# A change to a kernel

A Trainium2 kernel in raw Bass. Each change is traced through the code before it is run; then its result is given, and at the end why.

## The inputs

From the reference program:

~~~python
kernel_name = 'mk_gnn_resnorm_d4_gnn_r32_f2e241'
~~~

The reference program's inputs, by name, type and shape:

~~~text
x: float32 [3125, 128]
src: int32 [100000]
dst: int32 [100000]
L0_gnn_W: float32 [128, 128]
L0_gnn_b: float32 [128]
L0_gnn_a: float32 []
L1_gnn_W1_l: float32 [128, 128]
L1_gnn_b1: float32 [128]
L1_gnn_W1_r: float32 [128, 128]
L1_gnn_W2_l: float32 [128, 128]
L1_gnn_b2: float32 [128]
L1_gnn_W2_r: float32 [128, 128]
L2_gnn_weight: float32 [4, 128, 128]
L2_gnn_w_ih: float32 [384, 128]
L2_gnn_w_hh: float32 [384, 128]
L2_gnn_b_ih: float32 [384]
L2_gnn_b_hh: float32 [384]
L3_gnn_ctx: float32 [1, 64]
L3_gnn_W1: float32 [128, 128]
L3_gnn_b1: float32 [128]
L3_gnn_W2: float32 [128, 128]
L3_gnn_b2: float32 [128]
L3_gnn_Wg: float32 [64, 128]
L3_gnn_bg: float32 [128]
L3_gnn_Wb: float32 [64, 128]
~~~

## The kernel

This version passes the check below. Parts that the changes do not touch are left out, as marked.

~~~python
from contextlib import ExitStack
import concourse.bass as bass
from concourse import mybir
F32 = mybir.dt.float32
F16 = mybir.dt.float16
BF16 = mybir.dt.bfloat16
I32 = mybir.dt.int32
ALU = mybir.AluOpType
ACT = mybir.ActivationFunctionType
AX = mybir.AxisListType
D = 128
P = 125
N = 3125
NC = N // P
E = 100000
EC = E // P
W = 20
WC = NC * W
NWIN = -(-N // W)
LASTW = N - (NWIN - 1) * W
K = 4
RING = 2
# ... lines 23 to 25 left out
BIG = 1024.0
HALF = 0.5
ROUND = 12582912.0
# ... lines 29 to 34 stand in the diff
def build(nc, x_d, src_d, dst_d, w0_d, b0_d, a_d, w1l_d, b1_d, w1r_d, w2l_d, b2_d, w2r_d,
          gw_d, wih_d, whh_d, bih_d, bhh_d, ctx_d, w31_d, b31_d, w32_d, b32_d, wg_d, bg_d, wb_d, out_d):
    cm_s = nc.dram_tensor("chunk_bounds", [2, EC], F32, kind="Internal").ap()
    tab_s = nc.dram_tensor("window_table", [WP * 8], I32, kind="Internal").ap()
    wt_s = nc.dram_tensor("weights_turned", [4, D, D], F32, kind="Internal").ap()
    whh_s = nc.dram_tensor("whh_turned", [D, 3 * D], F32, kind="Internal").ap()
    wc_s = nc.dram_tensor("gate_weights", [4, D, 3 * D], F32, kind="Internal").ap()
    rows_s = nc.dram_tensor("gate_rows", [2, D], F32, kind="Internal").ap()
    x2_s = nc.dram_tensor("x2", [N, D], F32, kind="Internal").ap()
# ... lines 44 to 51 stand in the diff
            assert off % 4 == 0 and off + count * size <= ARENA, (off, count)
            words = -(-count * size // 4)
            v = arena[0:parts, off // 4:off // 4 + words]
            return (v if dt == F32 else v.bitcast(dt))[:, 0:count]
        O_XT, O_PA, O_PB, O_AG = 0, 12512, 31712, 44512
# ... lines 57 to 69 stand in the diff
        T = at(O_W + 1536, CPB * D, F32, P).rearrange("p (c f) -> p c f", f=D)
        WCG = at(O_W, 3 * D)
        WHH = at(O_W + 1536, 3 * D)
        O_P3 = O_PA + 12800
        GR = at(O_XS, CPB * P)
        GZ = at(O_U, CPB * P)
        GT = at(O_P3, CPB * P)
        NX = at(O_P3 + 2000, CPB * P)
        Y = at(O_P3 + 4000, CPB * D, F32, P).rearrange("p (c f) -> p c f", f=D)
        ident = at(O_ID, D)
# ... lines 80 to 86 stand in the diff
        mv = small["mv"][0:P].rearrange("p (c t) -> p c t", t=2)
# ... lines 88 to 94 stand in the diff
        LR = at(8832, RING * K * 128, F16, P)
        MR = at(10880, RING * K * WC, F16, P)
        KR = at(26880, RING * K, F16, P)
        WT = at(26896, NWIN, F32, P)
        ZZ = at(27524, 128, F16, P)
# ... lines 100 to 114 left out
        WR = at(O_AG, 14 * D)
        TW = at(0, 14 * D)
        WCT = at(10880, 12 * D)
        row = at(51680, 4 * D, F32, 1)
# ... lines 119 to 135 stand in the diff
            return P * b * CPB, P * chunks_of(b)
        plan = {}
        total = {}
        def event(name, key, inc=1):
            total[name] = total.get(name, 0) + inc
            plan[(name,) + key] = total[name]
        for s, (kind, pin, pout) in enumerate(STAGES):
            if kind != "prep":
                event("stage_w", (s,), 16 * {"gcn0": 2, "sage1": 3, "sage2": 3, "gru": 2, "gru_last": 2, "gcn1": 2, "gcn2": 3}[kind])
# ... lines 145 to 151 stand in the diff
                if kind != "prep":
                    own += ["agg_done", "ag_ready", "dense_done"]
                if kind in ("gcn0", "sage1", "sage2", "gcn1", "gcn2"):
                    own += ["dense_free", "u_ready"]
# ... lines 156 to 167 left out
                if kind in ("gcn0", "sage2", "gru_last", "gcn2"):
                    own += ["var_ready", "sd_ready"]
                if pout is not None:
                    own += ["parts_done"]
                for n in own:
                    event(n, k)
                if kind == "sage2":
                    event("x2_stored", k, 16)
                if kind == "gcn2":
                    event("out_stored", k, 16)
        def val(name, s, b=None):
            return plan[(name, s) if b is None else (name, s, b)]
        def before(name, s, b):
            keys = [(name, t, c) for t in range(s + 1) for c in range(NB) if (t, c) < (s, b)]
            for k in reversed(keys):
# ... lines 183 to 189 stand in the diff
                sp.dma_start(WR[:, k * D:(k + 1) * D], w).then_inc(S["weights_in"], 16)
            sp.dma_start(WR[:, 4 * D:7 * D].rearrange("p (g i) -> p g i", g=3),
                         wih_d.rearrange("(g p) i -> p g i", p=D)).then_inc(S["weights_in"], 16)
            sp.dma_start(WR[:, 7 * D:10 * D].rearrange("p (g i) -> p g i", g=3),
                         whh_d.rearrange("(g p) i -> p g i", p=D)).then_inc(S["weights_in"], 16)
            sp.dma_start(WR[:, 10 * D:14 * D].rearrange("p (l i) -> p l i", l=4),
                         gw_d.rearrange("l p i -> p l i")).then_inc(S["weights_in"], 16)
# ... lines 197 to 202 stand in the diff
            sp.dma_start(gb[:, 0:3], bih_d.rearrange("(g p) -> p g", p=D), allow_slow_non_contiguous=True).then_inc(S["weights_in"], 16)
            sp.dma_start(gb[:, 3:6], bhh_d.rearrange("(g p) -> p g", p=D), allow_slow_non_contiguous=True).then_inc(S["weights_in"], 16)
            sp.dma_start(ab, a_d.rearrange("(a b) -> a b", a=1).to_broadcast([P, 1])).then_inc(S["weights_in"], 16)
            sp.wait_ge(S["turned_kept"], 4)
            sp.dma_start(wt_s.rearrange("k p i -> p k i"),
                         TW[:, 0:4 * D].rearrange("p (k i) -> p k i", k=4)).then_inc(S["wc_kept"], 16)
            sp.dma_start(whh_s, TW[:, 7 * D:10 * D]).then_inc(S["wc_kept"], 16)
            sp.wait_ge(S["wc_done"], 4)
            sp.dma_start(wc_s.rearrange("l p i -> p l i"),
                         WCT.rearrange("p (l i) -> p l i", l=4)).then_inc(S["wc_kept"], 16)
            sp.wait_ge(S["wc_kept"], 48)
            sp.dma_start(ei, src_d.rearrange("(p f) -> p f", p=EP)).then_inc(S["sources_in"], 16)
            sp.wait_ge(S["rows_done"], 1)
            sp.dma_start(rows_s, row[:, 2 * D:4 * D]).then_inc(S["rows_kept"], 16)
            sp.wait_ge(S["dve_step"], step_at["bounds"])
            sp.dma_start(cm_s.rearrange("t (p j) -> p t j", p=EP),
# ... lines 219 to 232 stand in the diff
            for s, (kind, pin, pout) in enumerate(STAGES):
                if kind != "prep":
                    v = before("dense_done", s, 0)
# ... lines 236 to 238 left out
                    if v:
                        sp.wait_ge(S["parts_done"], v)
# ... lines 241 to 253 left out
                if kind == "gcn1":
                    sp.dma_start(WA, w31_d).then_inc(q, 16)
                    sp.dma_start(BB, b31_d.rearrange("(a k) -> a k", a=1).to_broadcast([P, D])).then_inc(q, 16)
                if kind == "gcn2":
                    sp.dma_start(WA, w32_d).then_inc(q, 16)
                    sp.dma_start(WB[0:P], rows_s[0:1, :].to_broadcast([P, D])).then_inc(q, 16)
                    sp.dma_start(BB, rows_s[1:2, :].to_broadcast([P, D])).then_inc(q, 16)
# ... lines 261 to 276 stand in the diff
                        if kind == "gru_last" and b == 0:
                            sp.wait_ge(S["x2_stored"], total["x2_stored"])
                        to = Y if kind == "gru_last" else RX
                        frm = x2v if kind == "gru_last" else xv
# ... lines 281 to 290 stand in the diff
            pool.memset(ident, 0.0).then_inc(S["consts"], 1)
            pool.wait_ge(S["consts"], 1)
            pool.affine_select(out=ident, in_=ident, compare_op=ALU.not_equal, fill=1.0, base=0,
                               pattern=[[-1, D]], channel_multiplier=1).then_inc(S["consts"], 1)
            pool.iota(WT, [[W * NC, NWIN]], base=0, channel_multiplier=0,
# ... lines 296 to 301 stand in the diff
            pool.memset(KEY[:, EC:ECP], -1.0).then_inc(S["consts"], 1)
            pool.wait_ge(S["rows_mm"], 1)
            pool.memset(LO[:, EC:ECP], -1.0).then_inc(S["consts"], 1)
            pool.wait_ge(S["keys_turned"], 4)
            pool.wait_ge(S["dve_step"], step_at["bounds"])
            pool.iota(CI, [[1, EC]], base=0, channel_multiplier=0,
# ... lines 308 to 314 stand in the diff
            made = {}
            def step(ins, name=None):
                if name is None:
                    n[0] += 1
                    ins.then_inc(S["dve_step"], 1)
                    dve.wait_ge(S["dve_step"], n[0])
                else:
                    made[name] = made.get(name, 0) + 1
                    ins.then_inc(S[name], 1)
                    dve.wait_ge(S[name], made[name])
            dve.wait_ge(S["edges_in"], 16)
# ... lines 326 to 331 left out
            step(dve.tensor_reduce(CM[:, EJ:2 * EJ], dwv, AX.X, ALU.min))
            step(dve.scalar_tensor_tensor(df, dw, float(WC - W), df, ALU.mult, ALU.add))
            step(dve.tensor_copy(dw, df))
            assert n[0] == step_at["bounds"]
# ... lines 336 to 341 stand in the diff
            step(dve.tensor_scalar(eh, eh, ROUND, None, ALU.add))
            step(dve.tensor_scalar(eh, eh, ROUND, None, ALU.subtract))
            step(dve.scalar_tensor_tensor(es, eh, -float(P), ef, ALU.mult, ALU.add))
            step(dve.scalar_tensor_tensor(dw, eh, float(W), dw, ALU.mult, ALU.add))
# ... lines 346 to 348 left out
            dve.tensor_tensor(row[:, 3 * D:4 * D], row[:, 3 * D:4 * D], ps[7][0:1, D:2 * D],
                              ALU.add).then_inc(S["rows_done"], 1)
            for g in range(4):
# ... lines 352 to 354 left out
                if g == 2:
                    dve.wait_ge(S["rows_mm"], 1)
                if g == 0:
# ... lines 358 to 364 stand in the diff
            for q in range(2):
                step(dve.tensor_scalar(TMP, CI, -1.0, BIG, ALU.mult, ALU.add))
                step(dve.scalar_tensor_tensor(TMP, CB[:, 0:EC], WID[:, q:q + 1], TMP, ALU.is_ge, ALU.mult))
                step(dve.tensor_reduce(WM[:, q:q + 1], TMP, AX.X, ALU.max))
# ... lines 369 to 376 left out
            step(dve.tensor_scalar(WM[:, 4:6], WM[:, 4:6], ROUND, None, ALU.add))
            step(dve.tensor_scalar(WM[:, 4:6], WM[:, 4:6], ROUND, None, ALU.subtract))
            dve.tensor_scalar(WM[:, 4:6], WM[:, 4:6], 1.0, None, ALU.max)
            step(dve.memset(TBI, 0))
# ... lines 381 to 386 stand in the diff
            dve.reg_mov(done, 0)
            regs = [dve.alloc_register("dve_first"), dve.alloc_register("dve_count")]
            with dve.Fori(0, NWIN) as w:
                dve.load(regs, TAB[0:1, bass.ds(w * 4, 2)])
                dve.reg_mov(chunk, regs[0])
                count = dve.snap(regs[1], min_val=1, max_val=EC // K)
                with dve.Fori(0, count) as _i:
                    c = dve.snap(chunk, min_val=0, max_val=EC - 1)
                    t = dve.snap(done, min_val=0, max_val=1 << 20)
                    slot = t & (RING - 1)
                    dve.wait_ge(S["hot_free"], t + 1)
                    rel = KR[:, bass.ds(slot * K, K)]
                    dve.tensor_scalar(rel, KEY[:, bass.ds(c, K)], WT[:, bass.ds(w, 1)], HALF,
                                      ALU.subtract, ALU.mult).then_inc(S["key_rel"], 1)
                    dve.tensor_tensor(LR[:, bass.ds(slot * (K * 128), P * K)].rearrange("p (a b) -> p a b", b=K),
                                      iotax[:, 0:P, :],
                                      LO[:, bass.ds(c, K)].rearrange("p (a b) -> p a b", a=1).broadcast_to([P, P, K]),
                                      ALU.is_equal).then_inc(S["hot_ready"], 1)
                    dve.wait_ge(S["key_rel"], t + 1)
                    dve.tensor_tensor(MR[:, bass.ds(slot * (K * WC), WC * K)].rearrange("p (a b) -> p a b", b=K),
                                      iotax,
                                      rel.rearrange("p (a b) -> p a b", a=1).broadcast_to([P, WC, K]),
                                      ALU.is_equal).then_inc(S["hot_ready"], 1)
                    dve.reg_add(done, done, 1)
                    dve.reg_add(chunk, chunk, K)
            dve.wait_ge(S["deg_mm"], 1)
            deg = ps[7][0:P, 0:NC]
            step(dve.tensor_scalar(s1, deg, 1.0, None, ALU.max))
# ... lines 415 to 421 stand in the diff
            def evac(s, b):
                kind = STAGES[s][0]
                if kind not in ("gcn0", "gcn1", "gcn2"):
                    return
                o_, m = cols(b)
                wait("agg_done", val("agg_done", s, b))
# ... lines 428 to 434 stand in the diff
            def each(m, fn, name=None):
                for j in range(m):
                    ins = fn(j)
                step(ins, name)
            def norm(s, b, v, m, name=None):
                each(m, lambda j: dve.bn_stats(st[:, j, :], v[:, j, :]))
                each(m, lambda j: dve.bn_aggr(mv[:, j, :], st[:, j, :]))
                step(dve.tensor_scalar(rs[:, 0:m], mv[:, 0:m, 1], EPS, None, ALU.add), "var_ready")
                wait("sd_ready", val("sd_ready", s, b))
# ... lines 444 to 478 stand in the diff
                    wait("dense_done", val("dense_done", s, b))
                if kind in ("gcn0", "gcn1"):
                    each(m, lambda j: dve.scalar_tensor_tensor(u[:, j, :], d0[:, j, :], own(dinv, j), BB,
                                                               ALU.mult, ALU.add), "dense_free")
                if kind == "gcn0":
                    step(dve.tensor_scalar(t, u, 0.0, ab[:, 0:1], ALU.min, ALU.mult))
                    step(dve.scalar_tensor_tensor(u, u, 0.0, t, ALU.max, ALU.add))
                    wait("rx_in", val("rx_in", s, b))
                    step(dve.tensor_tensor(u, u, RX[:, 0:m, :], ALU.add), "rx_free")
                    norm(s, b, u, m, "u_ready")
                    split2(u, cs, pout)
                if kind in ("sage1", "sage2"):
                    step(dve.tensor_tensor(u, d1, bb, ALU.add))
                    each(m, lambda j: dve.scalar_tensor_tensor(u[:, j, :], d0[:, j, :], own(s1, j), u[:, j, :],
# ... lines 493 to 513 stand in the diff
                    norm(s, b, u, m, "u_ready")
                if kind.startswith("gru"):
                    o_, q = cols(b)
                    r, z, g_, nx = GR[:, 0:q], GZ[:, 0:q], GT[:, 0:q], NX[:, 0:q]
                    wait("r_ready", val("r_ready", s, b))
                    step(dve.scalar_tensor_tensor(r, ps[5][:, 0:q], gb[:, 5:6], r, ALU.add, ALU.mult))
                    wait("z_ready", val("z_ready", s, b))
                    step(dve.tensor_tensor(r, r, ps[4][:, 0:q], ALU.add), "pre_n")
                    wait("n_ready", val("n_ready", s, b))
                    step(dve.tensor_tensor(g_, XT[:, o_:o_ + q], r, ALU.subtract))
                    step(dve.tensor_tensor(g_, g_, z, ALU.mult))
                    wait("tn_done", before("tn_done", s, b))
                    wait("nx_copied", before("nx_copied", s, b))
                    step(dve.tensor_tensor(nx, r, g_, ALU.add), "nx_ready")
                    wait("tn_done", val("tn_done", s, b))
# ... lines 529 to 531 left out
                    else:
                        wait("rx_in", val("rx_in", s, b))
                        y = Y[:, 0:m, :]
                        step(dve.scalar_tensor_tensor(y, y, 2.0, tn, ALU.mult, ALU.add), "tn_free")
                        norm(s, b, y, m)
                        each(m, lambda j: dve.tensor_scalar(y[:, j, :], y[:, j, :], own(dinv, j), None, ALU.mult), "u_ready")
                        split2(y, cs, pout)
            for s in range(NS):
# ... lines 540 to 544 left out
                for b in range(NB):
                    if b + 1 < NB:
                        evac(s, b + 1)
# ... lines 548 to 554 stand in the diff
                    i = pe.transpose(ps[g][:, (k % 4) * D:(k % 4 + 1) * D], WR[:, k * D:(k + 1) * D], ident)
                i.then_inc(S["weights_turned"], 1)
            pe.matmul(ps[7][0:1, 0:D], ctxc, WGB[:, 0:D], start=True, stop=True)
            pe.matmul(ps[7][0:1, D:2 * D], ctxc, WGB[:, D:2 * D], start=True, stop=True).then_inc(S["rows_mm"], 1)
            pe.wait_ge(S["turned_kept"], 4)
            for l in range(4):
                pe.matmul(ps[l][:, 0:3 * D], TW[:, (10 + l) * D:(11 + l) * D], TW[:, 4 * D:7 * D],
                          start=True, stop=True).then_inc(S["wc_mm"], 1)
            for g in range(4):
                if g == 0:
                    pe.wait_ge(S["dve_step"], step_at["keyd"])
# ... lines 566 to 572 left out
            pe.wait_ge(S["tab_back"], 16)
            pe.wait_ge(S["wc_done"], 4)
            done = pe.alloc_register("pe_steps_done")
            pe.reg_mov(done, 0)
            pe.sem_inc(S["hot_free"], RING)
            regs = [pe.alloc_register("pe_first"), pe.alloc_register("pe_count")]
            def window(w, bank):
# ... lines 580 to 608 stand in the diff
                    pe.wait_ge(S[name], v)
# ... lines 610 to 622 stand in the diff
                                      stop=k == NC - 1 and q == len(pin) - 1)
                i.then_inc(S["agg_done"], 1)
            def dense(s, b):
                kind = STAGES[s][0]
                o_, m = cols(b)
                if b == 0:
                    wait("stage_w", val("stage_w", s))
                wait("ag_ready", val("ag_ready", s, b))
                wait("dense_free", before("dense_free", s, b))
                wait("pre_n", before("pre_n", s, b))
                if kind.startswith("gru"):
                    xt = XT[:, o_:o_ + m]
                    if STAGES[s - 1][0] == "gru":
                        wait("nx_copied", val("nx_copied", s - 1, b))
                    else:
                        wait("xt_ready", val("xt_ready", s - 1, b))
# ... lines 639 to 643 left out
                else:
                    if kind.startswith("sage"):
                        wait("xs_ready", val("xs_ready", s, b))
# ... lines 647 to 651 left out
            def turn(s, b):
                kind = STAGES[s][0]
                if kind.startswith("gru"):
                    wait("nx_ready", val("nx_ready", s, b))
                    prev = (s, b - 1) if b else (s - 1, NB - 1)
                    if STAGES[prev[0]][0] == "gru":
                        wait("parts_done", val("parts_done", *prev))
                    elif b:
                        wait("tn_free", val("tn_free", *prev))
                    for j in range(chunks_of(b)):
                        i = pe.transpose(ps[6][0:P, j * D:(j + 1) * D], NX[:, j * P:(j + 1) * P], ident)
                    i.then_inc(S["tn_done"], 1)
# ... lines 664 to 684 stand in the diff
                act.wait_ge(S["weights_turned"], g + 1)
                m = (4 if g < 3 else 2) * D
                act.activation(TW[:, 4 * g * D:4 * g * D + m], ps[g][:, 0:m], ACT.Copy).then_inc(S["turned_kept"], 1)
            for l in range(4):
                act.wait_ge(S["wc_mm"], l + 1)
                act.activation(WCT[:, 3 * D * l:3 * D * (l + 1)], ps[l][:, 0:3 * D], ACT.Copy).then_inc(S["wc_done"], 1)
            act.wait_ge(S["gate_pre"], 1)
            act.activation(row[:, 2 * D:3 * D], row[:, 2 * D:3 * D], ACT.Sigmoid).then_inc(S["gate_done"], 1)
# ... lines 693 to 706 stand in the diff
            def evac(s, b):
                kind = STAGES[s][0]
                if kind not in ("sage1", "sage2", "gru", "gru_last"):
                    return
                o_, m = cols(b)
                wait("dense_done", before("dense_done", s, b))
                if kind.startswith("sage"):
                    if b == 0:
                        wait("rx_free", total["rx_free"])
                    wait("xt_ready", val("xt_ready", s - 1, b))
# ... lines 717 to 723 stand in the diff
                    o_, m = cols(b)
                    wait("tf_done", val("tf_done", s, b))
                    act.activation(XT[:, o_:o_ + m], ps[7][:, 0:m], ACT.Copy).then_inc(S["xt_ready"], 1)
            def gates(s, b):
                kind = STAGES[s][0]
                o_, q = cols(b)
                m = chunks_of(b)
                if kind.startswith("gru"):
                    wait("dense_done", val("dense_done", s, b))
                    wait("x2_stored", total["x2_stored"])
                    wait("tf_done", before("tf_done", 4, 0))
                    wait("parts_done", before("parts_done", 4, 0))
                    wait("nx_ready", before("nx_ready", s, b))
                    act.activation(GR[:, 0:q], ps[2][:, 0:q], ACT.Sigmoid, bias=gb[:, 0:1]).then_inc(S["r_ready"], 1)
                    act.activation(GZ[:, 0:q], ps[3][:, 0:q], ACT.Sigmoid, bias=gb[:, 1:2]).then_inc(S["z_ready"], 1)
                    wait("pre_n", val("pre_n", s, b))
                    act.activation(GR[:, 0:q], GR[:, 0:q], ACT.Tanh, bias=gb[:, 2:3]).then_inc(S["n_ready"], 1)
                if kind == "gru":
                    wait("nx_ready", val("nx_ready", s, b))
                    act.activation(XT[:, o_:o_ + q], NX[:, 0:q], ACT.Copy).then_inc(S["nx_copied"], 1)
                if kind in ("gcn0", "sage2", "gru_last", "gcn2"):
                    wait("var_ready", val("var_ready", s, b))
                    act.activation(rs[:, 0:m], rs[:, 0:m], ACT.Sqrt).then_inc(S["sd_ready"], 1)
            for b in range(NB):
                keep_turned(0, b)
            for s in range(1, NS):
                evac(s, 0)
# ... lines 751 to 759 stand in the diff
        'L2_gnn_b_hh', 'L3_gnn_ctx', 'L3_gnn_W1', 'L3_gnn_b1', 'L3_gnn_W2', 'L3_gnn_b2', 'L3_gnn_Wg', 'L3_gnn_bg',
        'L3_gnn_Wb']
_OUT = ((N, D), "float32")
# ... lines 763 to 778 left out
~~~

## The check

Each version is built for the chip and then run in the instruction-level simulator with its race detector on. The run must end, and the outputs must be finite and agree with the reference within bounds. A version can fail by a data race, a semaphore race, a deadlock, NaN or inf, wrong values, a read of memory that it has not written, or a refusal by the build. The simulator fills memory that was never written with NaN and refuses most reads of bytes that still belong to an earlier tile.

## Change 1, to the kernel above

~~~diff
--- before.py
+++ after.py
@@ -29,6 +29,7 @@
 CPB = 4
 NB = -(-NC // CPB)
 SCALE = 4096.0
+ROWB = 11.5
 EPS = 1e-5
 def chunks_of(b):
     return min(CPB, NC - CPB * b)
@@ -44,8 +45,9 @@
     with ExitStack() as ctx:
         def sem(name):
             return ctx.enter_context(nc.semaphore(name))
-        AT = ctx.enter_context(nc.sbuf_tensor("counts", [P, NC, N], F16))
-        ARENA = 55296
+        ATX = ctx.enter_context(nc.sbuf_tensor("counts", [P + 1, NC, N], F16))
+        AT = ATX[0:P]
+        ARENA = 56576
         arena = ctx.enter_context(nc.sbuf_tensor("arena", [128, ARENA // 4], F32))
         def at(off, count, dt=F32, parts=128):
             size = 2 if dt in (F16, BF16) else 4
@@ -57,13 +59,13 @@
         O_XS, O_U, O_W = 46528, 48576, 50624
         O_ID, O_SM = 54208, 54720
         XT = at(O_XT, N)
-        PA = [at(O_PA + 6400 * k, NC * D, BF16, P).rearrange("p (c f) -> p c f", f=D) for k in range(3)]
-        PAh = [at(O_PA + 6400 * k, NC * D, F16, P).rearrange("p (c f) -> p c f", f=D) for k in range(2)]
-        PBh = [at(O_PB + 6400 * k, NC * D, F16, P).rearrange("p (c f) -> p c f", f=D) for k in range(2)]
+        PA = [at(O_PA + 6400 * k, NC * D, F16, P).rearrange("p (c f) -> p c f", f=D) for k in range(2)]
+        PB = [at(O_PB + 6400 * k, NC * D, F16, P).rearrange("p (c f) -> p c f", f=D) for k in range(2)]
         AG = at(O_AG, CPB * P)
         XS = at(O_XS, CPB * P)
         RX = at(O_XS, CPB * D, F32, P).rearrange("p (c f) -> p c f", f=D)
-        U = at(O_U, CPB * D, F32, P).rearrange("p (c f) -> p c f", f=D)
+        U2 = [at(o, CPB * D, F32, P).rearrange("p (c f) -> p c f", f=D) for o in (O_U, O_PA + 12800)]
+        XALL = at(O_PB, NC * D, F32, P).rearrange("p (c f) -> p c f", f=D)
         WA = at(O_W, D)
         WB = at(O_W + 512, D)
         BB = at(O_W + 1024, D, F32, P)
@@ -80,7 +82,7 @@
         o = O_SM
         small = {}
         for name, cnt in (("dinv", NC), ("s1", NC), ("sd", NC), ("mv", 2 * CPB), ("rs", CPB), ("ab", 1),
-                          ("gb", 6), ("st", 6 * CPB)):
+                          ("gb", 6), ("st", 6 * CPB), ("sq", 3), ("mx", 3), ("sc", 3), ("si", 3), ("bd", 3), ("bc", 2)):
             small[name] = at(o, cnt)
             o += cnt * 4
         dinv, s1, sd = (small[k][0:P] for k in ("dinv", "s1", "sd"))
@@ -88,7 +90,12 @@
         st = small["st"][0:P].rearrange("p (c t) -> p c t", t=6)
         rs, ab = small["rs"][0:P], small["ab"][0:P]
         gb = small["gb"]
+        sq, mx, sc, si, bd, bc = (small[k] for k in ("sq", "mx", "sc", "si", "bd", "bc"))
         ones = at(o, 2, F16, P)
+        W31R = at(42496, D)
+        SQT = at(43520, D)
+        XE = at(10880, NC * D, F32, P)
+        DEGR = at(0, N, F16, NC)
         iotax = at(0, WC * K, F16, P).rearrange("p (n k) -> p n k", k=K)
         KEY = at(4000, ECP, F32, P)
         LO = at(7216, ECP, F16, P)
@@ -119,17 +126,17 @@
         ctxc = at(53728, 1, F32, 64)
         WGB = at(7216, 2 * D, F32, 64)
         ps = [ctx.enter_context(nc.psum_tensor(f"bank{i}", [128, 512], F32)) for i in range(8)]
-        names = ("weights_in edges_in sources_in consts weights_turned turned_kept wc_mm wc_done wc_kept rows_mm gate_pre "
+        names = ("x_in x_early sums_ready max_ready deg_in sums_done max_done bounds_root scales_ready weights_in edges_in sources_in consts weights_turned turned_kept wc_mm wc_done wc_kept rows_mm gate_pre "
                  "gate_done rows_done rows_kept dve_step keys_turned keys_kept cm_stored cm_back tab_stored "
-                 "tab_back key_rel hot_ready hot_free win_done win_kept deg_mm deg_plus deg_root stage_w rx_in "
+                 "tab_back pool_step key_rel hot_ready hot_free win_done win_kept deg_mm deg_plus deg_root stage_w rx_in "
                  "rx_free parts_done agg_done ag_ready dense_done dense_free xs_ready xt_ready u_ready tn_done "
                  "tn_free tf_done sd_ready var_ready r_ready z_ready pre_n n_ready nx_ready nx_copied x2_stored "
                  "out_stored").split()
         S = {n: sem(n) for n in names}
         block = ctx.enter_context(nc.Block())
-        STAGES = [("prep", None, PA), ("gcn0", PA, PBh), ("sage1", PBh, PA), ("sage2", PA, PBh),
-                  ("gru", PBh, PAh[0:2]), ("gru", PAh[0:2], PBh), ("gru", PBh, PAh[0:2]),
-                  ("gru_last", PAh[0:2], PBh), ("gcn1", PBh, PA), ("gcn2", PA, None)]
+        STAGES = [("prep", None, PA), ("gcn0", PA, PB), ("sage1", PB, PA), ("sage2", PA, PB),
+                  ("gru", PB, PA), ("gru", PA, PB), ("gru", PB, PA),
+                  ("gru_last", PA, PB), ("gcn1", PB, PA), ("gcn2", PA, None)]
         NS = len(STAGES)
         gru_no = {4: 0, 5: 1, 6: 2, 7: 3}
         def cols(b):
@@ -145,7 +152,7 @@
             for b in range(NB):
                 k = (s, b)
                 own = []
-                if kind in ("prep", "gcn0", "gru_last"):
+                if kind in ("gcn0", "gru_last"):
                     event("rx_in", k, 16)
                 if kind == "gcn0":
                     own += ["rx_free"]
@@ -183,7 +190,7 @@
                 if k in plan:
                     return plan[k]
             return None
-        step_at = {"bounds": 7, "keyd": 13, "table": 35}
+        step_at = {"bounds": 7, "keyd": 15, "table": 37}
         @block.sync
         def _(sp):
             for k, w in enumerate((w1l_d, w1r_d, w2l_d, w2r_d)):
@@ -197,6 +204,9 @@
             sp.dma_start(WGB[:, 0:D], wg_d).then_inc(S["weights_in"], 16)
             sp.dma_start(WGB[:, D:2 * D], wb_d).then_inc(S["weights_in"], 16)
             sp.dma_start(ctxc, ctx_d.rearrange("a k -> k a")).then_inc(S["weights_in"], 16)
+            sp.dma_start(W31R, w31_d).then_inc(S["weights_in"], 16)
+            sp.dma_start(bc[:, 0:1], b1_d.rearrange("(p a) -> p a", a=1)).then_inc(S["weights_in"], 16)
+            sp.dma_start(bc[:, 1:2], b31_d.rearrange("(p a) -> p a", a=1)).then_inc(S["weights_in"], 16)
             sp.dma_start(row[:, 0:D], bg_d.rearrange("(a k) -> a k", a=1)).then_inc(S["weights_in"], 16)
             sp.dma_start(row[:, D:2 * D], b32_d.rearrange("(a k) -> a k", a=1)).then_inc(S["weights_in"], 16)
             sp.dma_start(di, dst_d.rearrange("(p f) -> p f", p=EP)).then_inc(S["edges_in"], 16)
@@ -219,14 +229,17 @@
                          CM.rearrange("p (t j) -> p t j", t=2)).then_inc(S["cm_stored"], 16)
             sp.wait_ge(S["cm_stored"], 16)
             sp.wait_ge(S["keys_kept"], 4)
+            sp.dma_start(XE.rearrange("p (c f) -> p c f", f=D), x_d.rearrange("(c p) f -> p c f", p=P)).then_inc(S["x_early"], 16)
             for t in range(2):
                 sp.dma_start(CB[:, t * EC:(t + 1) * EC], cm_s[t:t + 1, :].to_broadcast([WP, EC])).then_inc(S["cm_back"], 16)
             sp.wait_ge(S["dve_step"], step_at["table"])
             sp.dma_start(tab_s.rearrange("(p k) -> p k", p=WP), TBI).then_inc(S["tab_stored"], 16)
             sp.wait_ge(S["tab_stored"], 16)
             sp.dma_start(TAB, tab_s.rearrange("(a k) -> a k", a=1)).then_inc(S["tab_back"], 16)
-            sp.wait_ge(S["wc_kept"], 48)
+            sp.dma_start(XALL, x_d.rearrange("(c p) f -> p c f", p=P)).then_inc(S["x_in"], 16)
             sp.wait_ge(S["rows_kept"], 16)
+            sp.wait_ge(S["win_kept"], 2 + NWIN)
+            sp.dma_start(DEGR, ATX[P:P + 1].rearrange("p c d -> p (c d)")).then_inc(S["deg_in"], 16)
             xv = x_d.rearrange("(c p) f -> p c f", p=P)
             x2v = x2_s.rearrange("(c p) f -> p c f", p=P)
             ov = out_d.rearrange("(c p) f -> p c f", p=P)
@@ -261,16 +274,9 @@
                 for b in range(NB):
                     n = chunks_of(b)
                     cs = slice(CPB * b, CPB * b + n)
-                    if kind in ("prep", "gcn0", "gru_last"):
-                        if kind == "prep" and b == 0:
-                            sp.wait_ge(S["deg_mm"], 1)
-                        if kind == "prep" and b:
-                            sp.wait_ge(S["u_ready"], val("u_ready", s, b - 1))
-                        if kind == "gcn0":
-                            if b:
-                                sp.wait_ge(S["rx_free"], val("rx_free", s, b - 1))
-                            else:
-                                sp.wait_ge(S["u_ready"], before("u_ready", s, 0))
+                    if kind in ("gcn0", "gru_last"):
+                        if kind == "gcn0" and b:
+                            sp.wait_ge(S["rx_free"], val("rx_free", s, b - 1))
                         if kind == "gru_last" and b:
                             sp.wait_ge(S["parts_done"], val("parts_done", s, b - 1))
                             sp.wait_ge(S["tf_done"], val("tf_done", s, b - 1))
@@ -281,10 +287,10 @@
                         sp.dma_start(to[:, 0:n, :], frm[:, cs, :]).then_inc(S["rx_in"], 16)
                     if kind == "sage2":
                         sp.wait_ge(S["u_ready"], val("u_ready", s, b))
-                        sp.dma_start(x2v[:, cs, :], U[:, 0:n, :]).then_inc(S["x2_stored"], 16)
+                        sp.dma_start(x2v[:, cs, :], U2[b % 2][:, 0:n, :]).then_inc(S["x2_stored"], 16)
                     if kind == "gcn2":
                         sp.wait_ge(S["u_ready"], val("u_ready", s, b))
-                        sp.dma_start(ov[:, cs, :], U[:, 0:n, :]).then_inc(S["out_stored"], 16)
+                        sp.dma_start(ov[:, cs, :], U2[b % 2][:, 0:n, :]).then_inc(S["out_stored"], 16)
             sp.wait_ge(S["out_stored"], total["out_stored"])
         @block.gpsimd
         def _(pool):
@@ -296,6 +302,9 @@
                       allow_small_or_imprecise_dtypes=True).then_inc(S["consts"], 1)
             pool.memset(ZZ, 0.0).then_inc(S["consts"], 1)
             pool.memset(ones, 1.0).then_inc(S["consts"], 1)
+            lrv = LR.rearrange("p (r k b) -> p r k b", r=RING, b=K)
+            pool.memset(lrv[:, :, P:P + 1, :], 1.0).then_inc(S["consts"], 1)
+            pool.memset(lrv[:, :, P + 1:128, :], 0.0).then_inc(S["consts"], 1)
             pool.wait_ge(S["wc_kept"], 48)
             pool.iota(iotax, [[1, WC], [0, K]], base=0, channel_multiplier=0,
                       allow_small_or_imprecise_dtypes=True).then_inc(S["consts"], 1)
@@ -308,7 +317,11 @@
                       allow_small_or_imprecise_dtypes=True).then_inc(S["consts"], 1)
             pool.iota(WID, [[1, 2]], base=0, channel_multiplier=2,
                       allow_small_or_imprecise_dtypes=True).then_inc(S["consts"], 1)
-        CONST_EARLY, CONST_IOTAX, CONST_ALL = 5, 8, 10
+            pool.wait_ge(S["sums_ready"], 1)
+            pool.partition_all_reduce(sq, sq, 128, bass.bass_isa.ReduceOp.add).then_inc(S["sums_done"], 1)
+            pool.wait_ge(S["max_ready"], 1)
+            pool.partition_all_reduce(mx, mx, 128, bass.bass_isa.ReduceOp.max).then_inc(S["max_done"], 1)
+        CONST_EARLY, CONST_IOTAX, CONST_ALL = 7, 8, 12
         @block.vector
         def _(dve):
             n = [0]
@@ -336,6 +349,12 @@
             dve.wait_ge(S["rows_mm"], 1)
             dve.tensor_tensor(row[:, 2 * D:3 * D], ps[7][0:1, 0:D], row[:, 0:D], ALU.add).then_inc(S["gate_pre"], 1)
             dve.tensor_tensor(gb[:, 0:2], gb[:, 0:2], gb[:, 3:5], ALU.add)
+            dve.wait_ge(S["weights_in"], 16 * 18)
+            for j, w in enumerate((WR[:, 0:D], WR[:, D:2 * D], W31R)):
+                step(dve.tensor_tensor_reduce(SQT, w, w, 1.0, 0.0, ALU.mult, ALU.add, sq[:, j:j + 1]),
+                     None if j < 2 else "sums_ready")
+            dve.scalar_tensor_tensor(mx[:, 0:2], bc, -1.0, bc, ALU.mult, ALU.max)
+            dve.memset(mx[:, 2:3], 0.0)
             dve.wait_ge(S["sources_in"], 16)
             step(dve.tensor_copy(ef, ei))
             step(dve.tensor_scalar(eh, ef, 1.0 / P, -0.5 + 0.5 / P, ALU.mult, ALU.add))
@@ -358,7 +377,7 @@
                     dve.wait_ge(S["wc_kept"], 48)
                 dve.tensor_scalar(to, ps[6][0:P, 0:4 * EP].rearrange("p (j c) -> p j c", j=4),
                                   1.0 if g < 2 else HALF, None, ALU.mult).then_inc(S["keys_kept"], 1)
-            dve.wait_ge(S["consts"], 6)
+            dve.wait_ge(S["consts"], CONST_IOTAX)
             step(dve.tensor_scalar(iotax, iotax, HALF, None, ALU.mult))
             dve.wait_ge(S["cm_back"], 32)
             dve.wait_ge(S["consts"], CONST_ALL)
@@ -381,6 +400,10 @@
             dve.tensor_copy(tb[:, :, 0:1], WM[:, 0:2].rearrange("p (q k) -> p q k", k=1))
             step(dve.tensor_copy(tb[:, :, 1:2], WM[:, 4:6].rearrange("p (q k) -> p q k", k=1)))
             assert n[0] == step_at["table"], n[0]
+            dve.wait_ge(S["x_early"], 16)
+            dve.tensor_reduce(mx[0:P, 2:3], XE, AX.X, ALU.max)
+            step(dve.tensor_reduce(bd[0:P, 0:1], XE, AX.X, ALU.min))
+            step(dve.scalar_tensor_tensor(mx[0:P, 2:3], bd[0:P, 0:1], -1.0, mx[0:P, 2:3], ALU.mult, ALU.max), "max_ready")
             dve.wait_ge(S["tab_back"], 16)
             done = dve.alloc_register("dve_steps_done")
             chunk = dve.alloc_register("dve_chunk")
@@ -415,7 +438,23 @@
             dve.reciprocal(s1, s1)
             dve.tensor_scalar(sd, deg, 1.0, None, ALU.add).then_inc(S["deg_plus"], 1)
             dve.wait_ge(S["deg_root"], 1)
-            step(dve.reciprocal(dinv, sd))
+            dve.reciprocal(dinv, sd)
+            dve.wait_ge(S["max_done"], 1)
+            dve.wait_ge(S["bounds_root"], 1)
+            dve.tensor_copy(bd[:, 0:1], mx[:, 2:3])
+            step(dve.tensor_tensor(bd[:, 1:2], sq[:, 0:1], sq[:, 1:2], ALU.add))
+            step(dve.scalar_tensor_tensor(bd[:, 1:2], bd[:, 1:2], ROWB, mx[:, 0:1], ALU.mult, ALU.add))
+            step(dve.scalar_tensor_tensor(bd[:, 2:3], sq[:, 2:3], ROWB, mx[:, 1:2], ALU.mult, ALU.add))
+            step(dve.tensor_scalar(bd, bd, 2.0 ** -60, 2.0 ** 100, ALU.max, ALU.min))
+            bi, sci, sii = bd.bitcast(I32), sc.bitcast(I32), si.bitcast(I32)
+            step(dve.tensor_scalar(bi, bi, 23, None, ALU.logical_shift_right))
+            step(dve.tensor_copy(sc, bi))
+            dve.tensor_scalar(si, sc, -14.0, None, ALU.add)
+            step(dve.tensor_scalar(sc, sc, -1.0, 268.0, ALU.mult, ALU.add))
+            step(dve.tensor_copy(bi, sc))
+            step(dve.tensor_scalar(sci, bi, 23, None, ALU.logical_shift_left))
+            step(dve.tensor_copy(bi, si))
+            step(dve.tensor_scalar(sii, bi, 23, None, ALU.logical_shift_left), "scales_ready")
             def wait(name, v):
                 if v:
                     dve.wait_ge(S[name], v)
@@ -428,7 +467,7 @@
                 wait("dense_done", before("dense_done", s, b))
                 wait("xt_ready", val("xt_ready", s - 1, b))
                 agg = ps[val("agg_done", s, b) % 2][:, 0:m]
-                scale = 1.0 / SCALE if kind == "gcn1" else 1.0
+                scale = {"gcn0": si[:, 0:1], "gcn1": 1.0 / SCALE, "gcn2": si[:, 2:3]}[kind]
                 made["ag_ready"] = made.get("ag_ready", 0) + 1
                 dve.scalar_tensor_tensor(AG[:, 0:m], agg, scale, XT[:, o_:o_ + m], ALU.mult,
                                          ALU.add).then_inc(S["ag_ready"], 1)
@@ -444,35 +483,31 @@
                 step(dve.reciprocal(rs[:, 0:m], rs[:, 0:m]))
                 each(m, lambda j: dve.tensor_scalar(v[:, j, :], v[:, j, :], mv[:, j, 0:1], rs[:, j:j + 1],
                                                     ALU.subtract, ALU.mult), name)
-            def split2(v, cs, out):
-                step(dve.tensor_scalar(out[0][:, cs, :], v, SCALE, None, ALU.mult))
-                step(dve.scalar_tensor_tensor(out[1][:, cs, :], v, SCALE, out[0][:, cs, :], ALU.mult,
+            def split2(v, cs, out, scale=SCALE):
+                step(dve.tensor_scalar(out[0][:, cs, :], v, scale, None, ALU.mult))
+                step(dve.scalar_tensor_tensor(out[1][:, cs, :], v, scale, out[0][:, cs, :], ALU.mult,
                                               ALU.subtract), "parts_done")
-            def split3(u, t, cs, out):
-                step(dve.tensor_copy(out[0][:, cs, :], u))
-                step(dve.tensor_tensor(t, u, out[0][:, cs, :], ALU.subtract))
-                step(dve.tensor_copy(out[1][:, cs, :], t))
-                step(dve.tensor_tensor(out[2][:, cs, :], t, out[1][:, cs, :], ALU.subtract), "parts_done")
             def elem(s, b):
                 kind, pin, pout = STAGES[s]
                 m = chunks_of(b)
                 c0 = CPB * b
                 cs = slice(c0, c0 + m)
-                u, t = U[:, 0:m, :], T[:, 0:m, :]
+                u, t = U2[b % 2][:, 0:m, :], T[:, 0:m, :]
                 d0 = ps[2][0:P, 0:m * D].rearrange("p (c f) -> p c f", f=D)
                 d1 = ps[3][0:P, 0:m * D].rearrange("p (c f) -> p c f", f=D)
                 bb = BB.rearrange("p (a f) -> p a f", a=1).broadcast_to([P, m, D])
                 def own(v, j):
                     return v[:, c0 + j:c0 + j + 1]
                 if not kind.startswith("gru"):
-                    wait("tf_done", before("tf_done", s, b))
-                    if b:
-                        wait("x2_stored", plan.get(("x2_stored", s, b - 1)))
-                        wait("out_stored", plan.get(("out_stored", s, b - 1)))
+                    if b >= 2:
+                        wait("tf_done", plan.get(("tf_done", s, b - 2)))
+                        wait("x2_stored", plan.get(("x2_stored", s, b - 2)))
+                        wait("out_stored", plan.get(("out_stored", s, b - 2)))
+                    else:
+                        wait("tf_done", before("tf_done", s, 0))
                 if kind == "prep":
-                    wait("rx_in", val("rx_in", s, b))
-                    each(m, lambda j: dve.tensor_scalar(u[:, j, :], RX[:, j, :], own(dinv, j), None, ALU.mult), "u_ready")
-                    split3(u, t, cs, pout)
+                    each(m, lambda j: dve.tensor_scalar(u[:, j, :], XALL[:, c0 + j, :], own(dinv, j), None, ALU.mult), "u_ready")
+                    split2(u, cs, pout, sc[0:P, 0:1])
                     return
                 wait("stage_w", val("stage_w", s))
                 if not kind.startswith("gru"):
@@ -493,21 +528,21 @@
                                                                ALU.mult, ALU.add), "dense_free")
                 if kind == "sage1":
                     step(dve.tensor_scalar(u, u, 0.0, None, ALU.max), "u_ready")
-                    split3(u, t, cs, pout)
+                    split2(u, cs, pout, sc[0:P, 1:2])
                 if kind == "sage2":
-                    step(dve.tensor_tensor(t, PBh[0][:, cs, :], PBh[1][:, cs, :], ALU.add))
+                    step(dve.tensor_tensor(t, PB[0][:, cs, :], PB[1][:, cs, :], ALU.add))
                     step(dve.scalar_tensor_tensor(u, t, 1.0 / SCALE, u, ALU.mult, ALU.add))
                     norm(s, b, u, m, "u_ready")
                     split2(u, cs, pout)
                 if kind == "gcn1":
                     step(dve.scalar_tensor_tensor(u, u, 0.2, u, ALU.mult, ALU.max))
                     each(m, lambda j: dve.tensor_scalar(u[:, j, :], u[:, j, :], own(dinv, j), None, ALU.mult), "u_ready")
-                    split3(u, t, cs, pout)
+                    split2(u, cs, pout, sc[0:P, 2:3])
                 if kind == "gcn2":
                     each(m, lambda j: dve.scalar_tensor_tensor(u[:, j, :], d0[:, j, :], own(dinv, j), WB[0:P],
                                                                ALU.mult, ALU.mult), "dense_free")
                     step(dve.tensor_tensor(u, u, bb, ALU.add))
-                    step(dve.tensor_tensor(t, PBh[0][:, cs, :], PBh[1][:, cs, :], ALU.add))
+                    step(dve.tensor_tensor(t, PB[0][:, cs, :], PB[1][:, cs, :], ALU.add))
                     step(dve.tensor_scalar(t, t, 1.0 / SCALE, None, ALU.mult))
                     each(m, lambda j: dve.scalar_tensor_tensor(u[:, j, :], t[:, j, :], own(sd, j), u[:, j, :],
                                                                ALU.mult, ALU.add))
@@ -548,7 +583,7 @@
                     elem(s, b)
         @block.tensor
         def _(pe):
-            pe.wait_ge(S["weights_in"], 16 * 15)
+            pe.wait_ge(S["weights_in"], 16 * 18)
             pe.wait_ge(S["consts"], CONST_EARLY)
             for g in range(4):
                 for k in range(4 * g, min(4 * g + 4, 14)):
@@ -580,29 +615,27 @@
                 pe.load(regs, TAB[0:1, bass.ds(w * 4, 2)])
                 count = pe.snap(regs[1], min_val=1, max_val=EC // K)
                 pe.wait_ge(S["win_kept"], w + 1)
-                pe.matmul(ps[bank][0:P, 0:2], ZZ[:, 0:P], ZZ[:, 0:2], start=True, stop=False, skip_group_check=True)
+                pe.matmul(ps[bank][:, 0:2], ZZ, ZZ[:, 0:2], start=True, stop=False, skip_group_check=True)
                 with pe.Fori(0, count) as _i:
                     t = pe.snap(done, min_val=0, max_val=1 << 20)
                     slot = t & (RING - 1)
                     pe.wait_ge(S["hot_ready"], 2 * t + 2)
-                    lo = LR[:, bass.ds(slot * (K * 128), P * K)].rearrange("p (a b) -> p a b", b=K)
+                    lo = LR[:, bass.ds(slot * (K * 128), 128 * K)].rearrange("p (a b) -> p a b", b=K)
                     mo = MR[:, bass.ds(slot * (K * WC), WC * K)].rearrange("p (a b) -> p a b", b=K)
                     for k in range(K):
-                        i = pe.matmul(ps[bank][0:P, 0:WC], lo[:, :, k], mo[:, :, k], start=False, stop=False,
+                        i = pe.matmul(ps[bank][:, 0:WC], lo[:, :, k], mo[:, :, k], start=False, stop=False,
                                       skip_group_check=True)
                     i.then_inc(S["hot_free"], 1)
                     pe.reg_add(done, done, 1)
-                pe.matmul(ps[bank][0:P, 0:2], ZZ[:, 0:P], ZZ[:, 0:2], start=False, stop=True,
+                pe.matmul(ps[bank][:, 0:2], ZZ, ZZ[:, 0:2], start=False, stop=True,
                           skip_group_check=True).then_inc(S["win_done"], 1)
             with pe.Fori(0, (NWIN - 1) // 2) as pair:
                 window(pair * 2, 0)
                 window(pair * 2 + 1, 1)
             window(NWIN - 1, 0)
-            pe.wait_ge(S["win_kept"], 2 + NWIN)
+            pe.wait_ge(S["deg_in"], 16)
             for c in range(NC):
-                for k in range(NC):
-                    i = pe.matmul(ps[7][0:P, c:c + 1], AT[:, k, c * P:(c + 1) * P], ones[:, 0:1],
-                                  start=k == 0, stop=k == NC - 1)
+                i = pe.matmul(ps[7][0:P, c:c + 1], DEGR[:, c * P:(c + 1) * P], ones[0:NC, 0:1], start=True, stop=True)
             i.then_inc(S["deg_mm"], 1)
             def wait(name, v):
                 if v:
@@ -610,13 +643,14 @@
             def spmm(s, b):
                 pin = STAGES[s][1]
                 o_, m = cols(b)
-                prev = before("agg_done", s, b)
                 g = val("agg_done", s, b)
                 if g > 2:
                     wait("ag_ready", g - 2)
                 agg = ps[g % 2][:, 0:m]
                 for k in range(NC):
                     if b == 0 and k % CPB == 0:
+                        if k // CPB >= NB - 2 or s == 1:
+                            turn(s - 1, k // CPB)
                         wait("parts_done", val("parts_done", s - 1, k // CPB))
                     for q, part in enumerate(pin):
                         i = pe.matmul(agg, part[:, k, :], AT[:, k, o_:o_ + m], start=k == 0 and q == 0,
@@ -664,21 +698,18 @@
                 if ("u_ready", s, b) in plan and kind != "gcn2":
                     wait("u_ready", val("u_ready", s, b))
                     wait("xt_ready", before("xt_ready", s, b))
-                    v = Y if kind == "gru_last" else U
+                    v = Y if kind == "gru_last" else U2[b % 2]
                     for j in range(chunks_of(b)):
                         i = pe.transpose(ps[7][:, j * P:(j + 1) * P], v[:, j, :], ident[0:P, 0:P])
                     i.then_inc(S["tf_done"], 1)
-            for b in range(NB):
-                turn(0, b)
             for s in range(1, NS):
                 spmm(s, 0)
                 for b in range(NB):
                     if b + 1 < NB:
                         spmm(s, b + 1)
                     dense(s, b)
-                    if b:
+                    if 0 < b < NB - 1:
                         turn(s, b - 1)
-                turn(s, NB - 1)
         @block.scalar
         def _(act):
             for g in range(4):
@@ -693,14 +724,16 @@
             act.sem_inc(S["win_kept"], 2)
             def keep(w, bank, m):
                 act.wait_ge(S["win_done"], w + 1)
-                v = ps[bank][0:P, 0:WC].rearrange("p (c d) -> p c d", d=W)[:, :, 0:m]
-                act.activation(AT[:, :, bass.ds(w * W, m)], v, ACT.Copy).then_inc(S["win_kept"], 1)
+                v = ps[bank][0:P + 1, 0:WC].rearrange("p (c d) -> p c d", d=W)[:, :, 0:m]
+                act.activation(ATX[:, :, bass.ds(w * W, m)], v, ACT.Copy).then_inc(S["win_kept"], 1)
             with act.Fori(0, (NWIN - 1) // 2) as pair:
                 keep(pair * 2, 0, W)
                 keep(pair * 2 + 1, 1, W)
             keep(NWIN - 1, 0, LASTW)
             act.wait_ge(S["deg_plus"], 1)
             act.activation(sd, sd, ACT.Sqrt).then_inc(S["deg_root"], 1)
+            act.wait_ge(S["sums_done"], 1)
+            act.activation(sq, sq, ACT.Sqrt).then_inc(S["bounds_root"], 1)
             def wait(name, v):
                 if v:
                     act.wait_ge(S[name], v)
@@ -717,7 +750,8 @@
                     act.activation(XS[:, 0:m], XT[:, o_:o_ + m], ACT.Copy).then_inc(S["xs_ready"], 1)
                 wait("agg_done", val("agg_done", s, b))
                 agg = ps[val("agg_done", s, b) % 2][:, 0:m]
-                scale = 1.0 if kind == "sage2" else 1.0 / SCALE
+                scale = si[:, 1:2] if kind == "sage2" else 1.0 / SCALE
+                wait("scales_ready", 1)
                 act.activation(AG[:, 0:m], agg, ACT.Copy, scale=scale).then_inc(S["ag_ready"], 1)
             def keep_turned(s, b):
                 if ("xt_ready", s, b) in plan:
@@ -751,9 +785,10 @@
                 for b in range(NB):
                     if b + 1 < NB:
                         evac(s, b + 1)
-                    if b:
+                    if 0 < b < NB - 1:
                         keep_turned(s, b - 1)
                     gates(s, b)
+                keep_turned(s, NB - 2)
                 keep_turned(s, NB - 1)
 _INS = ['x', 'src', 'dst', 'L0_gnn_W', 'L0_gnn_b', 'L0_gnn_a', 'L1_gnn_W1_l', 'L1_gnn_b1', 'L1_gnn_W1_r',
         'L1_gnn_W2_l', 'L1_gnn_b2', 'L1_gnn_W2_r', 'L2_gnn_weight', 'L2_gnn_w_ih', 'L2_gnn_w_hh', 'L2_gnn_b_ih',
~~~

### Trace

1. The hunks in order.
   - ROWB = 11.5 is new. `ATX` has P+1 = 126 partitions and ARENA is 56576.
   - PA and PB become two F16 parts each. `U2` is two buffers at 48576 and 25312. XALL is at 31712.
   - New smalls: sq, mx, sc, si, bd, bc. New views: W31R, SQT, XE, DEGR.
   - New semaphores; `rx_in` is dropped for prep; keyd is 15 and table is 37.
   - SP adds three weight loads, XE, XALL and DEGR. Several RX waits go. The x2 and out stores read `U2[b % 2]`.
   - Pool adds two LR memsets and two all-reduces; the constants become 7, 8, 12.
   - DVE adds norms, maxima and scale exponents. split3 becomes a scaled split2, and store waits move to b-2.
   - PE makes 128-row windows and a short degree matmul; the last turns move into the next spmm.
   - ACT keeps 126 rows, adds a root, and takes a pointer scale.

2. Space. Counts take 25*3125*2 = 156250 bytes, rounded to 156256. With 56576 that is 212832, and the usable size is about 208 KiB. It just fits. Smalls: 118+17 = 135 words from 54720 end at 55260; `ones` starts there, 4-aligned.

3. Constants. ident 1, select 2, WT 3, ZZ 4, ones 5, two LR memsets 7, iotax 8, KEY 9, LO 10, CI 11, WID 12. These match 7, 8, 12. The two unnamed norm steps lift 13 to 15 and 35 to 37; the third step uses `sums_ready`. Weight loads number 15+3 = 18, and both PE and DVE wait for 16 * 18.

4. Degree row. LR column 125 is one, so PSUM row 125 sums MR over the edge partitions. A pad key of -1 gives a negative `rel`, which matches no iotax value. DVE writes only P*K elements per slot, so the ones survive. The count row goes to DEGR as 25 rows of 3125. SP waits `win_kept` 2+NWIN first, so iotax and KEY under DEGR are finished. The shapes [1, 78125] and [25, 3125] differ, but `rows_s` [2, D] from a [1, 2D] row is the same kind of copy. Each degree column is one start=True matmul, so nothing accumulates across columns.

5. Is XE or XALL laid over live bytes? XE 10880..23680 covers WCT, whose store SP waited for through `wc_kept` 48. It covers MR, which DVE writes only after the `max_ready` step. XALL 31712..44512 covers W31R and SQT, read before step 37, for which SP waits. The addresses of TAB, CB and TMP are left out, so no finding follows there.

6. Scales. With exponent e, sc is 2^(141-e) and si is 2^(e-141). The bound is below 2^(e-126), so the product stays below 2^15, within F16. Normed rows have length near sqrt(128) = 11.31 < 11.5. The gcn1 neighbour sum is at most deg+1, cancelled by dinv squared. si[0], si[1], si[2] are used at gcn0, sage2 and gcn2, matching sc at prep, sage1 and gcn1. DVE shifts raw bits and copies small integers, both exact.

7. Does the moved turn order deadlock? Within a stage PE turns 0..4, then 5 at k=20 and 6 at k=24 of the next spmm(·,0). elem(s,6) waits for tf_done(s,4), issued in iteration b=5. In gru_last, elem(7,5) needs tn_done(7,5). PE reaches it after dense(7,6), which within stage 7 needs only pre_n(7,5) and ag_ready(7,6); ACT issues evac(7,6) before gates(7,5). At turn(7,6) the tn transposes precede the u_ready wait. tf_done(7,5) lets SP load Y, then var_ready lets ACT pass gates(7,6) and reach keep_turned(7,5). The cycle does not close.

8. U2[1] 25312..27360 covers GT and 48 bytes of NX. The GRU gates wait for all of `x2_stored`, tf_done and parts_done before r_ready, and DVE writes GT after that. On return to gcn1, DVE has waited tn_done(7,6). RX at gcn0, b=0 lost its u_ready wait, but prep no longer reads RX and SP sits behind `win_kept`. These places are ordered.

9. U2 reuse by the stores. SP: `sp.wait_ge(S["u_ready"], val("u_ready", s, b))`, then a store adding 16 to `x2_stored`. DVE: `wait("x2_stored", plan.get(("x2_stored", s, b - 2)))`.
   - b=0: store 0 from U2[0], planned value 16.
   - b=1: no store wait; u_ready(1) lets SP issue store 1 at once, planned 32.
   - b=2: DVE waits for 16 before rewriting U2[0]. Stores 0 and 1 may both be in flight on one semaphore.
   - b=6: DVE waits for 80 while stores 4 and 5 may both be in flight.

10. Does value 16 prove store 0 has landed? The Trainium skill's DMA page says each participating engine adds its own 1, the sequencer posts the other 16-k at once, and two DMAs in flight on one semaphore can satisfy the earlier count jointly. It asks for one semaphore per in-flight slot. With 125 partitions k is 5: store 1 can post 11 immediately, and 5 more can come from any mix. Issue on one SP queue does not order completion. The former b-1 wait left only one store in flight.

11. Does another wait cover it? tf_done(s,b-2) orders only the PE read of U2, not the DMA read. In gcn2 the same happens with `out_stored` and no turns at all: b=2 waits for 16, b=6 for 80. Nothing printed between SP and DVE separates the two stores.

12. Remaining risks: a pointer `scale` on an ACT Copy has a legal [128,1] operand by the ScalarE page; the all-reduce operands lie in SBUF. Neither shows a fault. The leading forecast is a semaphore race, first at sage2 on `x2_stored` and again at gcn2 on `out_stored`; the U2 overwrite is its data-race consequence. The doubt is whether the detector treats stores from one queue as ordered.

Verdict before the run: it fails with a semaphore race (chance of passing: 42 in 100).

### Result

The version failed with a semaphore race.

~~~text
SemaphoreRace: DVE (I-989) waits for semaphore $161 x2_stored >= 16, which can be met by SP (I-122) (incremented it to 16) and also by SP (I-124) (incremented it to 32): on hardware the wait may pass after either.
~~~

## Trying a fix

Steps 9 and 10 found it: 16 and 32 are SP's stores 0 and 1 on `x2_stored`; DVE's b=2 wait wants 16. SP must hold each store until the previous one lands, on `out_stored` too. Separately, nothing waits for `x_in` before DVE reads `XALL`.

~~~diff
--- before.py
+++ after.py
@@ -288,7 +288,11 @@
                     if kind == "sage2":
                         sp.wait_ge(S["u_ready"], val("u_ready", s, b))
+                        if b:
+                            sp.wait_ge(S["x2_stored"], val("x2_stored", s, b - 1))
                         sp.dma_start(x2v[:, cs, :], U2[b % 2][:, 0:n, :]).then_inc(S["x2_stored"], 16)
                     if kind == "gcn2":
                         sp.wait_ge(S["u_ready"], val("u_ready", s, b))
+                        if b:
+                            sp.wait_ge(S["out_stored"], val("out_stored", s, b - 1))
                         sp.dma_start(ov[:, cs, :], U2[b % 2][:, 0:n, :]).then_inc(S["out_stored"], 16)
             sp.wait_ge(S["out_stored"], total["out_stored"])
@@ -507,4 +511,5 @@
                         wait("tf_done", before("tf_done", s, 0))
                 if kind == "prep":
+                    wait("x_in", 16)
                     each(m, lambda j: dve.tensor_scalar(u[:, j, :], XALL[:, c0 + j, :], own(dinv, j), None, ALU.mult), "u_ready")
                     split2(u, cs, pout, sc[0:P, 0:1])
~~~

Store 1's increments now follow SP's wait for 16, so they come after the increments that DVE's wait counts; the same holds for every later store. Both halves of `U2` stay in use. The SP waits depend only on stores already issued, and `XALL` is loaded before the windows end, so no cycle arises. Counts and space are unchanged. A hidden fault in the arena overlays or left-out lines remains the main risk, so passing is likely. Chance of passing: 80 in 100.

The patched version passed the check.

The run confirms the patch as a whole on the simulator, not on a chip. The SP waits cure the shared-semaphore fault and keep both `U2` buffers, but give up the overlap of two stores. The fix's "SP must hold each store" is stricter than the rule: a semaphore for each half of `U2` would serve too, since DVE's wait for store b-2 would then order store b's increments after it. The `x_in` wait was not tested alone, so no run shows that it was needed. The forecast's "`XALL` is loaded before the windows end" is too strong: its load is only issued before SP's `win_kept` wait.

## Why change 1 failed

An increment that a wait did not count is safe if it is ordered after that wait or after the counted increments; otherwise, if it can help to meet the wait in their place, it races. The Trainium skill's DMA page gives the hardware reason. The former b-1 wait ordered each store's increments after the previous store's. By that page a chip could be harmed too: DVE may rewrite `U2[0]` while store 0 still reads it, and wrong rows reach `x2_s`.

The trace in hindsight. The forecast of the race was right; steps 9 and 10 decided it. The mix that step 10 speaks of includes store 0's own 11 posted at once, so 22 can stand with no data landed. The result settles step 12's doubt: the checker does not take the increments of two stores issued on one queue as ordered. Step 5 asked only what `XALL` overlies and missed that prep reads `XALL[:, c0 + j, :]` with no printed wait on `x_in`; SP's later waits do not cover it. Step 5 left TAB, CB and TMP open because their addresses are left out.

To carry over. When a buffer is doubled and its reuse wait moves back one batch, check whether two DMAs can now be in flight on one semaphore while a wait counts only the earlier one. For a load newly hoisted out of a loop, look for the reader's wait on its new semaphore.
